# A change to a kernel

A Trainium2 kernel in Tile for eight cores. Each change is traced through the code before it is run; then its result is given, and at the end why.

## The reference

~~~python
import numpy as np
import jax
import jax.numpy as jnp
def _softmax(x, axis=-1):
    return jax.nn.softmax(x, axis=axis)
def _gelu(x):
    return jax.nn.gelu(x, approximate=True)
def _silu(x):
    return jax.nn.silu(x)
def _sigmoid(x):
    return jax.nn.sigmoid(x)
def _layernorm(x, axis=-1, eps=1e-05):
    m = jnp.mean(x, axis=axis, keepdims=True)
    v = jnp.var(x, axis=axis, keepdims=True)
    return (x - m) / jnp.sqrt(v + eps)
def _scatter_add(tgt, idx, src, axis=0):
    return tgt.at[idx].add(src)
def _segment_sum(src, seg, n):
    return jax.ops.segment_sum(src, seg, n)
kernel_name = 'mk_macaron_d1_jaxref_r4_4761e6'
def setup_float32(seed: int=0):
    np.random.seed(seed)
    _w = jnp.asarray
    def _L0_attn_setup():
        import jax, jax.numpy as jnp
        import numpy as np
        H = 256
        B_SZ = 4
        L = 512
        key = jax.random.key(0)
        ks = jax.random.split(key, 7)
        s_in = 1.0 / np.sqrt(H)
        x = jax.random.normal(ks[0], (B_SZ, L, H), dtype=jnp.float32)
        W_proj = jax.random.uniform(ks[1], (4 * H, H), minval=-s_in, maxval=s_in, dtype=jnp.float32)
        W_delta = jax.random.uniform(ks[2], (H, H), minval=-s_in, maxval=s_in, dtype=jnp.float32)
        b_delta = jax.random.uniform(ks[3], (H,), minval=-s_in, maxval=s_in, dtype=jnp.float32)
        A = 0.02 * jax.random.normal(ks[4], (1, 1, H), dtype=jnp.float32)
        Bp = 0.02 * jax.random.normal(ks[5], (1, H, 1), dtype=jnp.float32)
        D = jnp.ones((1,), dtype=jnp.float32)
        return {'x': x, 'W_proj': W_proj, 'A': A, 'Bp': Bp, 'D': D, 'W_delta': W_delta, 'b_delta': b_delta}
    _L0_attn_in = _L0_attn_setup()
    def _L0_ffn_setup():
        import math
        import jax, jax.numpy as jnp
        import numpy as np
        CAPACITY_FACTOR = 1.25
        key = jax.random.key(0)
        ks = jax.random.split(key, 5)
        B, S, H, F, E = (4, 1024, 256, 256, 32)
        scale_in = 1.0 / math.sqrt(H)
        scale_mid = 1.0 / math.sqrt(F)
        return {'x': jax.random.normal(ks[0], (B, S, H), dtype=jnp.float32), 'w_router': jax.random.normal(ks[1], (H, E), dtype=jnp.float32) * scale_in, 'w_gate': jax.random.normal(ks[2], (E, H, F), dtype=jnp.float32) * scale_in, 'w_up': jax.random.normal(ks[3], (E, H, F), dtype=jnp.float32) * scale_in, 'w_down': jax.random.normal(ks[4], (E, F, H), dtype=jnp.float32) * scale_mid}
    _L0_ffn_in = _L0_ffn_setup()
    _d = {'L0_attn_x': _L0_attn_in['x'], 'L0_attn_W_proj': _L0_attn_in['W_proj'], 'L0_attn_A': _L0_attn_in['A'], 'L0_attn_Bp': _L0_attn_in['Bp'], 'L0_attn_D': _L0_attn_in['D'], 'L0_attn_W_delta': _L0_attn_in['W_delta'], 'L0_attn_b_delta': _L0_attn_in['b_delta'], 'L0_ffn_w_router': _L0_ffn_in['w_router'], 'L0_ffn_w_gate': _L0_ffn_in['w_gate'], 'L0_ffn_w_up': _L0_ffn_in['w_up'], 'L0_ffn_w_down': _L0_ffn_in['w_down']}
    _x0 = _d['L0_attn_x']
    _d['L0_attn_x'] = jax.random.normal(jax.random.fold_in(jax.random.key(0), 1), (8, 2048, 256), dtype=_x0.dtype)
    del _x0
    return _d
def reference_float32(L0_attn_x, L0_attn_W_proj, L0_attn_A, L0_attn_Bp, L0_attn_D, L0_attn_W_delta, L0_attn_b_delta, L0_ffn_w_router, L0_ffn_w_gate, L0_ffn_w_up, L0_ffn_w_down):
    def _L0_attn_ref(x, W_proj, A, Bp, D, W_delta, b_delta):
        import jax, jax.numpy as jnp
        import numpy as np
        H = 256
        B_SZ = 4
        L = 512
        h = x.shape[-1]
        proj = x @ W_proj.T
        delta, Bs, Cs, residual = jnp.split(proj, 4, axis=-1)
        delta = jax.nn.softplus(delta @ W_delta.T + b_delta)
        A1 = A[0, 0]
        B1 = Bp[0, :, 0]
        dA = jnp.exp(delta * A1) * B1
        dB = jnp.cumsum(delta * B1, axis=1)
        uC = jnp.sum(x * Cs, axis=1, keepdims=True)
        Csum = jnp.sum(Cs, axis=1, keepdims=True)
        y = dA * uC + dB * Csum
        return y + residual * D
    def _L0_ffn_ref(x, w_router, w_gate, w_up, w_down):
        import math
        import jax, jax.numpy as jnp
        import numpy as np
        CAPACITY_FACTOR = 1.25
        B, S, H = x.shape
        E = w_gate.shape[0]
        T = B * S
        C = int(math.ceil(CAPACITY_FACTOR * T / E))
        xt = x.reshape(T, H)
        logits = xt @ w_router
        probs = jax.nn.softmax(logits, axis=-1)
        top1 = jnp.argmax(probs, axis=-1)
        gate = jnp.take_along_axis(probs, top1[:, None], axis=1)[:, 0]
        onehot = jax.nn.one_hot(top1, E, dtype=jnp.int32)
        pos = jnp.cumsum(onehot, axis=0)[jnp.arange(T), top1] - 1
        accepted = pos < C
        slot = jnp.where(accepted, top1 * C + pos, E * C)
        buf = jnp.zeros((E * C + 1, H), dtype=x.dtype).at[slot].set(xt)
        buf = buf[:E * C].reshape(E, C, H)
        g = jnp.einsum('ech,ehf->ecf', buf, w_gate)
        u = jnp.einsum('ech,ehf->ecf', buf, w_up)
        y = jnp.einsum('ecf,efh->ech', jax.nn.silu(g) * u, w_down)
        out_tok = y.reshape(E * C, H)[jnp.clip(slot, 0, E * C - 1)]
        out_tok = jnp.where(accepted[:, None], out_tok * gate[:, None], 0.0)
        return (xt + out_tok).reshape(B, S, H)
    x = L0_attn_x
    x = x + 0.5 * _L0_ffn_ref(_layernorm(x, axis=-1), L0_ffn_w_router, L0_ffn_w_gate, L0_ffn_w_up, L0_ffn_w_down)
    x = x + _L0_attn_ref(_layernorm(x, axis=-1), L0_attn_W_proj, L0_attn_A, L0_attn_Bp, L0_attn_D, L0_attn_W_delta, L0_attn_b_delta)
    x = x + 0.5 * _L0_ffn_ref(_layernorm(x, axis=-1), L0_ffn_w_router, L0_ffn_w_gate, L0_ffn_w_up, L0_ffn_w_down)
    return x
_drawn_inputs = setup_float32
def setup_float32(seed=0):
    import zlib
    import numpy as np
    out = dict(_drawn_inputs(seed))
    spreads = {}
    factors = {}
    for name, (base, spread) in spreads.items():
        noise = np.random.default_rng([zlib.crc32(name.encode()), seed]).standard_normal(out[name].shape)
        drawn = base * np.exp(spread * noise) if base else spread * noise
        out[name] = jnp.asarray(drawn.astype(out[name].dtype))
    for name, factor in factors.items():
        out[name] = (out[name] * factor).astype(out[name].dtype)
    return out
def setup_inputs():
    return {k: jnp.asarray(v).astype(jnp.bfloat16) for k, v in setup_float32(0).items()}
def reference(**inputs):
    out = reference_float32(**{k: v.astype(jnp.float32) for k, v in inputs.items()})
    return jax.tree.map(lambda v: v.astype(jnp.bfloat16), out)
~~~

## The kernel

This version passes the check below.

~~~python
import contextlib
import numpy as np
from concourse import mybir, bass
from concourse.libnrt import (
    PhysicalAddress,
    get_dma_mask_from_physical,
    logical_to_physical_core_id,
)
dt = mybir.dt
AF = mybir.ActivationFunctionType
ALU = mybir.AluOpType
AX = mybir.AxisListType
P, H, E, NT, L = 128, 256, 32, 16, 2048
NG, GT = 4, 4
CAP = 640
OV = 15
NB = 48
EPS = 1e-5
F32, BF, I32 = dt.float32, dt.bfloat16, dt.int32
ET = mybir.EngineType
def input_shard_spec():
    return {"L0_attn_x": (("core_a", "core_b", "hbm"), None, None)}
class K:
    pass
LNEXP = "natural_log_exp_and_others"
def load_consts(k):
    nc, cp = k.nc, k.cp
    ident = np.eye(P, dtype=np.float32)
    tri = np.triu(np.ones((P, P), np.float32), 1)
    rev = np.tile((E - np.arange(E)).astype(np.float32), (P, 1))
    pidx = np.arange(P, dtype=np.float32)[:, None]
    oio = np.tile(np.arange(OV, dtype=np.float32), (P, 1))
    eio = np.tile(np.arange(E, dtype=np.float32), (P, 1))
    packed = np.concatenate([ident, tri, rev, pidx, oio, eio], 1)
    c = nc.inline_tensor(np.ascontiguousarray(packed), "kconst")
    ct = cp.tile([P, packed.shape[1]], F32, name="ct")
    nc.scalar.dma_start(out=ct[:], in_=c[:, :])
    k.identf = ct[:, 0:P]
    k.rev = ct[:, 2 * P : 2 * P + E]
    k.pidx = ct[:, 2 * P + E : 2 * P + E + 1]
    q = 2 * P + E + 1
    k.oio = ct[:, q : q + OV]
    k.eio = ct[:, q + OV : q + OV + E]
    k.ident = cp.tile([P, P], BF, name="ident")
    nc.vector.tensor_copy(k.ident[:], ct[:, 0:P])
    k.tri = cp.tile([P, P], BF, name="tri")
    nc.vector.tensor_copy(k.tri[:], ct[:, P : 2 * P])
    k.ones = cp.tile([P, 512], BF, name="ones")
    nc.vector.memset(k.ones[:], 1.0)
    k.zero = cp.tile([P, GT * E], BF, name="zero")
    nc.vector.memset(k.zero[:], 0.0)
    k.nhalf = cp.tile([P, GT], F32, name="nhalf")
    nc.vector.memset(k.nhalf[:], -0.5)
    k.eps = cp.tile([P, 1], F32, name="eps")
    nc.vector.memset(k.eps[:], EPS)
    before = np.zeros((8, P, 8), np.float32)
    for r in range(8):
        before[r, :, :r] = 1.0
    btab = nc.inline_tensor(before, "kbefore")
    k.before = cp.tile([P, 8], F32, name="before")
    pid = nc.sync.partition_id()
    nc.sync.dma_start(
        out=k.before[:],
        in_=btab[bass.ds(pid, 1), :, :].rearrange("a p r -> (a p) r"),
    )
    wr = cp.tile([P, 2, E], BF, name="wr")
    nc.scalar.dma_start(
        out=wr[:], in_=k.ins["L0_ffn_w_router"].rearrange("(k p) e -> p k e", p=P)
    )
    k.wr = wr
def sp_dma(k, out, in_):
    d = k.nc.sync.dma_start(out=out, in_=in_)
    if k.sp_last is not None:
        after(k, d, k.sp_last)
    k.sp_last = d
def load_expert_weights(k, q):
    for e0 in (4 * q, 4 * q + 2):
        es = slice(e0, e0 + 2)
        for kk in range(2):
            rows = slice(kk * P, (kk + 1) * P)
            for s, name in ((2 * kk, "L0_ffn_w_gate"), (2 * kk + 1, "L0_ffn_w_up"), (4 + kk, "L0_ffn_w_down")):
                sp_dma(k, k.W[:, es, s, :], k.ins[name][es, rows, :].rearrange("e p f -> p e f"))
def load_blocks(k, f, q):
    xrows = f.xbuf[:, :].rearrange("(e r) h -> r e h", r=L)
    if q == 0:
        f.xbs = [k.sp.tile([P, 16, H], BF, name=n) for n in ("xlT", "dl")]
    sp_dma(k, f.xbs[q // 4][:, 4 * (q % 4) : 4 * (q % 4) + 4, :], xrows[0:P, 4 * q : 4 * q + 4, :])
def after(k, inst, prev):
    k.tc.add_manual_dep(
        inst.ins,
        prev.ins.name,
        mybir.DependencyInfo(mybir.DependencyClass.NoSync, mybir.DependencyReason.DATA),
        reason="phase order",
    )
def layernorm_group(k, src, g, dst, f=None):
    nc, sp = k.nc, k.sp
    st = sp.tile([P, GT, 6], F32, name="ln_st")
    mv = sp.tile([P, GT, 2], F32, name="ln_mv")
    for j in range(GT):
        nc.vector.bn_stats(st[:, j, :], src[:, g * GT + j, :])
        nc.vector.bn_aggr(mv[:, j, :], st[:, j, :])
    rstd = sp.tile([P, GT], F32, name="ln_rstd")
    ve = sp.tile([P, GT], F32, name="ln_ve")
    if f is None:
        nc.vector.tensor_scalar(ve[:], mv[:, :, 1], EPS, None, ALU.add)
        k.pows.append(nc.gpsimd.tensor_tensor(rstd[:], ve[:], k.nhalf[:], ALU.pow))
    else:
        ln = nc.scalar.activation(ve[:], mv[:, :, 1], AF.Ln, bias=k.eps[:])
        if k.behind is not None:
            after(k, ln, k.behind)
        nc.scalar.activation(rstd[:], ve[:], AF.Exp, scale=-0.5)
    nb = sp.tile([P, GT], F32, name="ln_nb")
    nc.vector.scalar_tensor_tensor(nb[:], mv[:, :, 0], -1.0, rstd[:], ALU.mult, ALU.mult)
    for j in range(GT):
        if j:
            nc.scalar.activation(
                dst[:, g * GT + j, 0:H],
                src[:, g * GT + j, :],
                AF.Identity,
                bias=nb[:, j : j + 1],
                scale=rstd[:, j : j + 1],
            )
        else:
            nc.vector.tensor_scalar(
                dst[:, g * GT + j, 0:H],
                src[:, g * GT + j, :],
                rstd[:, j : j + 1],
                nb[:, j : j + 1],
                ALU.mult,
                ALU.add,
            )
    if f is not None:
        ts = slice(g * GT, (g + 1) * GT)
        nc.vector.tensor_scalar(f.hs[:, ts], rstd[:], 0.5, 1.0, ALU.mult, ALU.add)
        nc.vector.tensor_scalar(f.hb[:, ts], nb[:], 0.5, None, ALU.mult)
def transpose_group(k, src, g, dst):
    nc = k.nc
    tp = k.pp.tile([P, 2, GT, P], BF, name="pA")
    for kk in range(2):
        for j in range(GT):
            nc.tensor.transpose(tp[:, kk, j, :], src[:, g * GT + j, kk * P : (kk + 1) * P], k.ident[:])
    nc.scalar.copy(dst, tp[:].rearrange("p k j t -> p k (j t)"))
def ffn_front_group(k, f, g):
    nc, sp = k.nc, k.sp
    layernorm_group(k, f.src, g, f.xn, f)
    xnT = sp.tile([P, 2, GT * P], BF, name="xnT")
    transpose_group(k, f.xn, g, xnT[:])
    lg = k.pp.tile([P, GT, E], F32, name="pB")
    for j in range(GT):
        for kk in range(2):
            nc.tensor.matmul(
                lg[:, j, :], lhsT=xnT[:, kk, j * P : (j + 1) * P], rhs=k.wr[:, kk, :], start=kk == 0, stop=kk == 1
            )
    ts = slice(g * GT, (g + 1) * GT)
    mx = sp.tile([P, GT], F32, name="mx")
    nc.vector.tensor_reduce(mx[:], lg[:], AX.X, ALU.max)
    nc.vector.tensor_tensor(f.ds[:, ts, :], lg[:], mx[:].unsqueeze(2).to_broadcast([P, GT, E]), ALU.subtract)
    sc = sp.tile([P, GT, E], F32, name="sc")
    revb = k.rev.unsqueeze(1).to_broadcast([P, GT, E])
    nc.vector.scalar_tensor_tensor(sc[:], f.ds[:, ts, :], 0.0, revb, ALU.is_equal, ALU.mult)
    nc.vector.tensor_reduce(f.fi[:, ts], sc[:], AX.X, ALU.max)
    nc.vector.tensor_tensor(
        f.oh[:, ts, :], revb, f.fi[:, ts].unsqueeze(2).to_broadcast([P, GT, E]), ALU.is_equal
    )
    rk = k.pp.tile([P, GT, E], F32, name="pC")
    oh = f.oh
    t0 = g * GT
    nc.tensor.matmul(
        rk[:].rearrange("p j e -> p (j e)"),
        lhsT=k.ident[:],
        rhs=k.zero[:],
        start=True,
        stop=False,
    )
    for t in range(t0):
        nc.tensor.matmul(
            rk[:],
            lhsT=k.ones[:, 0:P],
            rhs=oh[:, t, :].unsqueeze(1).to_broadcast([P, GT, E]),
            start=False,
            stop=False,
            skip_group_check=True,
        )
    for j in range(1, GT):
        for jj in range(j):
            nc.tensor.matmul(
                rk[:, j, :],
                lhsT=k.ones[:, 0:P],
                rhs=oh[:, t0 + jj, :],
                start=False,
                stop=False,
                skip_group_check=True,
            )
    nc.tensor.matmul(
        rk[:].rearrange("p j e -> p (j e)"),
        lhsT=k.tri[:],
        rhs=oh[:, ts, :].rearrange("p j e -> p (j e)"),
        start=False,
        stop=True,
    )
    rs = sp.tile([P, GT, E], F32, name="rs")
    nc.vector.tensor_tensor(rs[:], rk[:], oh[:, ts, :], ALU.mult)
    nc.vector.tensor_reduce(f.rank[:, ts], rs[:], AX.X, ALU.add)
    row = sp.tile([P, GT], F32, name="row")
    nc.vector.scalar_tensor_tensor(row[:], f.fi[:, ts], -float(L), f.rank[:, ts], ALU.mult, ALU.add)
    nc.vector.tensor_scalar(f.ri[:, ts], row[:], float(E * L), None, ALU.add)
    for j in range(GT):
        sc_i = nc.gpsimd.indirect_dma_start(
            out=f.xbuf[:, :],
            out_offset=bass.IndirectOffsetOnAxis(ap=f.ri[:, t0 + j : t0 + j + 1], axis=0),
            in_=f.xn[:, t0 + j, :],
            in_offset=None,
        )
        key = f"scatter{f.i}"
        k.tc.declare_no_dep(sc_i.ins, group=key, reason="each token has a row of its own")
        k.tc.add_to_no_dep_group(key, sc_i.ins)
def ffn_probs(k, f):
    nc, sp = k.nc, k.sp
    ex = sp.tile([P, NT, E], F32, name="sel")
    nc.scalar.activation(ex[:], f.ds[:], AF.Exp)
    se = sp.tile([P, NT], F32, name="se")
    nc.vector.tensor_reduce(se[:], ex[:], AX.X, ALU.add)
    f.gt = sp.tile([P, NT], F32, name="gt")
    nc.vector.reciprocal(f.gt[:], se[:])
def ffn_counts(k, f):
    nc, sp = k.nc, k.sp
    cnt = sp.tile([P, E], F32, name="cnt")
    cps = k.pp.tile([P, E], F32, name="pB")
    for t in range(NT):
        nc.tensor.matmul(cps[:], lhsT=k.ones[:, 0:P], rhs=f.oh[:, t, :], start=t == 0, stop=t == NT - 1)
    nc.vector.tensor_copy(cnt[:], cps[:])
    f.cnt = cnt
    every = sp.tile([P, 8, E], F32, name="every")
    with k.tc.collective(replica_groups=[list(range(8))], shared_outs=[every[:]], sems=1) as cc:
        inc = cc.remote_dma_broadcast_einops(every[:], cnt[:], remote_sem=cc.sems[0], repeat="R p e -> S p R e")
        cc.wait_inc(cc.sems[0], inc, acquire=[every[:]])
    f.every = every
def ffn_accept(k, f):
    nc, sp = k.nc, k.sp
    prv = sp.tile([P, 8, E], F32, name="prv")
    nc.vector.tensor_tensor(prv[:], f.every[:], k.before[:].unsqueeze(2).to_broadcast([P, 8, E]), ALU.mult)
    prior = sp.tile([P, E], F32, name="prior")
    nc.vector.tensor_reduce(prior[:], prv[:].rearrange("p r e -> p e r"), AX.X, ALU.add)
    room = sp.tile([P, E], F32, name="room")
    nc.vector.tensor_scalar(room[:], prior[:], -1.0, float(CAP), ALU.mult, ALU.add)
    f.na = sp.tile([P, E], F32, name=f"na{f.i}")
    nc.vector.scalar_tensor_tensor(f.na[:], room[:], 0.0, f.cnt[:], ALU.max, ALU.min)
def ffn_map(k, f, na):
    nc, sp = k.nc, k.sp
    c1 = sp.tile([P, E], I32, name="c1")
    nc.vector.tensor_scalar(c1[:], na[:], 127.0, None, ALU.add)
    c2 = sp.tile([P, E], I32, name="c2")
    nc.vector.tensor_scalar(c2[:], c1[:], 7, None, ALU.arith_shift_right)
    nb = sp.tile([P, E], F32, name="nb")
    nc.vector.tensor_scalar(nb[:], c2[:], -float(f.skip), 0.0, ALU.add, ALU.max)
    cum = sp.tile([P, E], F32, name="cum")
    nc.vector.tensor_tensor_scan(cum[:], k.ones[:, 0:E], nb[:], 0.0, ALU.mult, ALU.add)
    bb = sp.tile([P, E], F32, name=f"bb{f.i}")
    nc.vector.tensor_tensor(bb[:], cum[:], nb[:], ALU.subtract)
    f.tot = sp.tile([P, 1], I32, name=f"tot{f.i}")
    nc.vector.tensor_copy(f.tot[:], cum[:, E - 1 : E])
    def col(name):
        return sp.tile([P, 1], F32, name=name)
    done, eo, bo, no = sp.tile([P, E], F32, name="done"), col("eo"), col("bo"), col("no")
    nc.vector.scalar_tensor_tensor(done[:], cum[:], k.pidx, k.ones[:, 0:E], ALU.is_le, ALU.mult, accum_out=eo[:])
    dm = sp.tile([P, E], F32, name="dm")
    nc.vector.scalar_tensor_tensor(dm[:], done[:], 1.0, nb[:], ALU.mult, ALU.mult, accum_out=bo[:])
    dn = sp.tile([P, E], F32, name="dn")
    nc.vector.scalar_tensor_tensor(dn[:], k.eio, eo[:], na[:], ALU.is_equal, ALU.mult, accum_out=no[:])
    jo = col("jo")
    nc.vector.tensor_scalar(jo[:], k.pidx, bo[:], float(f.skip), ALU.subtract, ALU.add)
    vals = sp.tile([P, 3], F32, name="vals")
    nc.vector.scalar_tensor_tensor(vals[:, 0:1], eo[:], float(E), eo[:], ALU.is_lt, ALU.mult)
    nc.vector.scalar_tensor_tensor(vals[:, 1:2], eo[:], float(E), jo[:], ALU.is_lt, ALU.mult)
    lm = col("lm")
    nc.vector.scalar_tensor_tensor(lm[:], vals[:, 1:2], -float(P), no[:], ALU.mult, ALU.add)
    lm2 = col("lm2")
    nc.vector.tensor_scalar(lm2[:], lm[:], -1.0, 0.0, ALU.add, ALU.max)
    nc.vector.tensor_scalar(vals[:, 2:3], lm2[:], 127.0, None, ALU.min)
    dgv = sp.tile([P, 3, NB], BF, name="dgv")
    nc.vector.tensor_tensor(
        dgv[:],
        k.ident[:, 0:NB].unsqueeze(1).to_broadcast([P, 3, NB]),
        vals[:].unsqueeze(2).to_broadcast([P, 3, NB]),
        ALU.mult,
    )
    mp = k.pp.tile([P, 3, NB], F32, name="pB")
    nc.tensor.matmul(
        mp[:].rearrange("p a o -> p (a o)"),
        lhsT=k.ones[:, 0:P],
        rhs=dgv[:].rearrange("p a o -> p (a o)"),
        start=True,
        stop=True,
    )
    f.oe = sp.tile([P, NB], I32, name=f"oe{f.i}")
    nc.vector.tensor_copy(f.oe[:], mp[:, 0, :])
    i1 = sp.tile([P, NB], F32, name="i1")
    nc.vector.tensor_scalar(i1[:], mp[:, 2, :], k.pidx, None, ALU.min)
    i2 = sp.tile([P, NB], F32, name="i2")
    nc.vector.scalar_tensor_tensor(i2[:], mp[:, 1, :], float(P), i1[:], ALU.mult, ALU.add)
    f.orow = sp.tile([P, NB], I32, name=f"orow{f.i}")
    nc.vector.scalar_tensor_tensor(f.orow[:], mp[:, 0, :], float(L), i2[:], ALU.mult, ALU.add)
    f.bb = bb
def ffn_slots(k, f):
    nc, sp = k.nc, k.sp
    ohf = f.oh
    def pick(v, name):
        sel = sp.tile([P, NT, E], F32, name="sel")
        nc.vector.tensor_tensor(sel[:], ohf[:], v[:].unsqueeze(1).to_broadcast([P, NT, E]), ALU.mult)
        o = sp.tile([P, NT], F32, name=name)
        nc.vector.tensor_reduce(o[:], sel[:], AX.X, ALU.add)
        return o
    nt = pick(f.na, "nt")
    ob = pick(f.bb, "ob")
    acc = sp.tile([P, NT], F32, name="acc")
    nc.vector.tensor_tensor(acc[:], f.rank[:], nt[:], ALU.is_lt)
    b = sp.tile([P, NT], F32, name="sb")
    nc.vector.tensor_scalar(b[:], ob[:], float(P), float(P * (E - 1) * f.skip), ALU.mult, ALU.add)
    if f.skip:
        first = sp.tile([P, NT], F32, name="first")
        nc.vector.tensor_scalar(first[:], f.rank[:], float(P), None, ALU.is_lt)
        a = sp.tile([P, NT], F32, name="sa")
        nc.vector.tensor_scalar(a[:], f.fi[:], -float(P), float(P * E), ALU.mult, ALU.add)
        d = sp.tile([P, NT], F32, name="sd")
        nc.vector.tensor_tensor(d[:], a[:], b[:], ALU.subtract)
        nc.vector.tensor_tensor(d[:], d[:], first[:], ALU.mult)
        nc.vector.tensor_tensor(b[:], d[:], b[:], ALU.add)
    nc.vector.tensor_tensor(b[:], b[:], f.rank[:], ALU.add)
    f.slot = sp.tile([P, NT], I32, name=f"slot{f.i}")
    nc.vector.tensor_tensor(f.slot[:], b[:], acc[:], ALU.mult)
    gt = f.gt
    f.gate = sp.tile([P, NT], F32, name=f"gate{f.i}")
    nc.vector.scalar_tensor_tensor(f.gate[:], acc[:], 0.5, gt[:], ALU.mult, ALU.mult)
def ffn_experts(k, f):
    nc, sp, W = k.nc, k.sp, k.W
    yrows = f.ybuf[:, :].rearrange("(b p) h -> p b h", p=P)
    yos = [sp.tile([P, 16, H], BF, name=n) for n in ("cs", "xl")]
    for q in range(8):
        xb = f.xbs[q // 4][:, 4 * (q % 4) : 4 * (q % 4) + 4, :]
        yo = yos[q // 4][:, 4 * (q % 4) : 4 * (q % 4) + 4, :]
        for hf in range(2):
            e0 = 4 * q + 2 * hf
            tp = k.pp.tile([P, 2, 2, P], BF, name="pA")
            for b in range(2):
                for kk in range(2):
                    nc.tensor.transpose(tp[:, kk, b, :], xb[:, 2 * hf + b, kk * P : (kk + 1) * P], k.ident[:])
            xT = sp.tile([P, 2, 2, P], BF, name="xT")
            nc.vector.tensor_copy(xT[:], tp[:])
            gp = k.pp.tile([P, 2, 2, P], F32, name="pB")
            up = k.pp.tile([P, 2, 2, P], F32, name="pC")
            for dst, s in ((gp, 0), (up, 1)):
                for b in range(2):
                    for j in range(2):
                        for kk in range(2):
                            nc.tensor.matmul(
                                dst[:, b, j, :],
                                lhsT=W[:, e0 + b, 2 * kk + s, j * P : (j + 1) * P],
                                rhs=xT[:, kk, b, :],
                                start=kk == 0,
                                stop=kk == 1,
                            )
            si = sp.tile([P, 2, 2, P], BF, name="si")
            nc.scalar.activation(si[:], gp[:], AF.Silu)
            hT = sp.tile([P, 2, 2, P], BF, name="hT")
            nc.vector.tensor_tensor(hT[:], up[:], si[:], ALU.mult)
            yp = k.pp.tile([P, 2, H], F32, name="pD")
            for b in range(2):
                for j in range(2):
                    nc.tensor.matmul(
                        yp[:, b, :], lhsT=hT[:, b, j, :], rhs=W[:, e0 + b, 4 + j, :], start=j == 0, stop=j == 1
                    )
            ev = nc.scalar.copy(yo[:, 2 * hf : 2 * hf + 2, :], yp[:])
        nc.sync.dma_start(out=yrows[:, 4 * q : 4 * q + 4, :], in_=yo)
        if q % 2 == 1:
            ts = slice(q // 2 * GT, (q // 2 + 1) * GT)
            for t in range(ts.start, ts.stop):
                bs = nc.gpsimd.tensor_scalar(
                    f.base[:, t, :], f.src[:, t, :], f.hs[:, t : t + 1], f.hb[:, t : t + 1], ALU.mult, ALU.add
                )
                k.tc.add_manual_dep(
                    bs.ins,
                    ev.ins.name,
                    mybir.DependencyInfo(mybir.DependencyClass.NoSync, mybir.DependencyReason.DATA),
                    reason="phase order",
                )
def ffn_blocks(k, f, few, more):
    n = k.nc.values_load(f.tot[0:1, 0:1], min_val=0, max_val=E + OV)
    with k.tc.If(n > few) as cmp:
        blocks_unit(k, f, range(0, more))
        with k.tc.If(n > more):
            blocks_unit(k, f, range(more, OV if f.skip else E + OV))
    if few:
        with cmp.Else():
            blocks_unit(k, f, range(0, few))
def blocks_unit(k, f, todo):
    nc, sp, W = k.nc, k.sp, k.W
    ev, xb, xT, hh = {}, {}, {}, {}
    def head(o):
        ev[o] = nc.tensor.value_load(f.oe[0:1, o : o + 1], min_val=0, max_val=E - 1)
        xb[o] = k.yg.tile([P, H], BF, name="yg")
        nc.gpsimd.indirect_dma_start(
            out=xb[o][:],
            out_offset=None,
            in_=f.xbuf[:, :],
            in_offset=bass.IndirectOffsetOnAxis(ap=f.orow[:, o : o + 1], axis=0),
        )
    def first(o):
        tp = k.pp.tile([P, 2, P], BF, name="pA")
        for kk in range(2):
            nc.tensor.transpose(tp[:, kk, :], xb[o][:, kk * P : (kk + 1) * P], k.ident[:])
        xT[o] = sp.tile([P, 2, P], BF, name="xT")
        nc.vector.tensor_copy(xT[o][:], tp[:])
    def second(o):
        gu = k.pp.tile([P, 2, H], F32, name="pB")
        for kk in range(2):
            nc.tensor.matmul(
                gu[:],
                lhsT=xT[o][:, kk, :],
                rhs=W[:, bass.ds(ev[o], 1), 2 * kk : 2 * kk + 2, :].rearrange("p a c f -> p (a c) f"),
                start=kk == 0,
                stop=kk == 1,
            )
        si = sp.tile([P, H], BF, name="si")
        nc.scalar.activation(si[:], gu[:, 0, :], AF.Silu)
        hh[o] = sp.tile([P, H], BF, name="hho")
        nc.vector.tensor_tensor(hh[o][:], gu[:, 1, :], si[:], ALU.mult)
    def third(o):
        tp2 = k.pp.tile([P, 2, P], BF, name="pC")
        for kk in range(2):
            nc.tensor.transpose(tp2[:, kk, :], hh[o][:, kk * P : (kk + 1) * P], k.ident[:])
        hT = sp.tile([P, 2, P], BF, name="hT")
        nc.scalar.copy(hT[:], tp2[:])
        yp = k.pp.tile([P, H], F32, name="pD")
        for j in range(2):
            nc.tensor.matmul(
                yp[:],
                lhsT=hT[:, j, :],
                rhs=W[:, bass.ds(ev[o], 1), 4 + j, :].rearrange("p a f -> p (a f)"),
                start=j == 0,
                stop=j == 1,
            )
        yo = k.yo4.tile([P, H], BF, name="yo4")
        nc.vector.tensor_copy(yo[:], yp[:])
        row = (E * f.skip + o) * P
        (nc.gpsimd if f.skip else nc.sync).dma_start(out=f.ybuf[row : row + P, :], in_=yo[:])
    todo = list(todo)
    m, ahead = len(todo), 6
    for o in todo[:ahead]:
        head(o)
    for i in range(m + 2):
        if i < m:
            first(todo[i])
        if 0 <= i - 1 < m:
            second(todo[i - 1])
        if 0 <= i - 2 < m:
            third(todo[i - 2])
        if i + ahead < m:
            head(todo[i + ahead])
def ffn_gather_group(k, f, g):
    f.yg = getattr(f, "yg", {})
    for t in range(g * GT, (g + 1) * GT):
        f.yg[t] = k.yg.tile([P, H], BF, name="yg")
        ld = k.nc.gpsimd.indirect_dma_start(
            out=f.yg[t][:],
            out_offset=None,
            in_=f.ybuf[:, :],
            in_offset=bass.IndirectOffsetOnAxis(ap=f.slot[:, t : t + 1], axis=0),
        )
        if f.skip and g > 1:
            after(k, ld, k.pows[g - 2])
def ffn_combine_group(k, f, g, dst, make_base):
    nc = k.nc
    for t in range(g * GT, (g + 1) * GT):
        if make_base:
            bs = nc.scalar.activation(
                f.base[:, t, :], f.src[:, t, :], AF.Identity, bias=f.hb[:, t : t + 1], scale=f.hs[:, t : t + 1]
            )
        nc.vector.scalar_tensor_tensor(
            dst(t), f.yg[t][:], f.gate[:, t : t + 1], f.base[:, t, :], ALU.mult, ALU.add
        )
def attn_weights(k):
    nc, sp, cp, ins = k.nc, k.sp, k.cp, k.ins
    wp = ins["L0_attn_W_proj"]
    wall = sp.tile([P, 6, H], BF, name="cs")
    for i, r0 in enumerate((0, 512, 768)):
        nc.scalar.dma_start(
            out=wall[:, 2 * i : 2 * i + 2, :], in_=wp[r0 : r0 + H, :].rearrange("(c p) h -> p c h", p=P)
        )
    wd = sp.tile([P, 2, H], BF, name="dl")
    nc.scalar.dma_start(out=wd[:], in_=ins["L0_attn_W_delta"].rearrange("(c p) h -> p c h", p=P))
    vecs = sp.tile([P, 3, 2], BF, name="vecs")
    with nc.allow_non_contiguous_dma(reason="256-element vectors"):
        nc.scalar.dma_start(out=vecs[:, 0, :], in_=ins["L0_attn_A"].rearrange("a b (c p) -> p (a b c)", p=P))
        nc.scalar.dma_start(out=vecs[:, 1, :], in_=ins["L0_attn_Bp"].rearrange("a (c p) b -> p (a b c)", p=P))
        nc.scalar.dma_start(out=vecs[:, 2, :], in_=ins["L0_attn_b_delta"].rearrange("(c p) -> p c", p=P))
        dv = sp.tile([P, 1], BF, name="dv")
        nc.scalar.dma_start(out=dv[:], in_=ins["L0_attn_D"][:].unsqueeze(0).to_broadcast([P, 1]))
    k.vec = cp.tile([P, 3, 2], F32, name="vec")
    nc.vector.tensor_copy(k.vec[:], vecs[:])
    dvf = sp.tile([P, 1], F32, name="dvf")
    nc.vector.tensor_copy(dvf[:], dv[:])
    def tr(src):
        tp = k.pp.tile([P, 2, H], BF, name="pA")
        for c in range(2):
            for kk in range(2):
                nc.tensor.transpose(tp[:, kk, c * P : (c + 1) * P], src[:, c, kk * P : (kk + 1) * P], k.ident[:])
        return tp
    tp = tr(wd)
    wdT = sp.tile([P, 2, H], BF, name="xlT")
    nc.vector.tensor_copy(wdT[:], tp[:])
    tp = tr(wall[:, 2:4, :])
    k.wcT = cp.tile([P, 2, H], BF, name="wcT")
    nc.vector.tensor_copy(k.wcT[:], tp[:])
    k.wc = cp.tile([P, 2, H], BF, name="wc")
    nc.vector.tensor_copy(k.wc[:], wall[:, 2:4, :])
    tp = tr(wall[:, 4:6, :])
    k.wrT = cp.tile([P, 2, H], BF, name="wrT")
    nc.vector.tensor_scalar(k.wrT[:], tp[:], dvf[:], None, ALU.mult)
    wf = k.pp.tile([P, 2, H], F32, name="pB")
    for kk in range(2):
        for m in range(2):
            nc.tensor.matmul(
                wf[:, kk, :], lhsT=wall[:, m, kk * P : (kk + 1) * P], rhs=wdT[:, m, :], start=m == 0, stop=m == 1
            )
    k.wfT = cp.tile([P, 2, H], BF, name="wfT")
    nc.vector.tensor_copy(k.wfT[:], wf[:])
def attn_front_group(k, a, g):
    nc, sp = k.nc, k.sp
    layernorm_group(k, k.res, g, a.xl)
    transpose_group(k, a.xl, g, a.xlT[:, :, g * 512 : (g + 1) * 512])
    for c in range(2):
        for j in range(GT):
            t = g * GT + j
            nc.tensor.matmul(
                a.G[c][:, 0 : H + 1],
                lhsT=a.xl[:, t, c * P : (c + 1) * P],
                rhs=a.xl[:, t, 0 : H + 1],
                start=t == 0,
                stop=t == NT - 1,
            )
    for c in range(2):
        z = k.pp.tile([P, 512], F32, name="pB")
        for kk in range(2):
            nc.tensor.matmul(
                z[:],
                lhsT=k.wfT[:, kk, c * P : (c + 1) * P],
                rhs=a.xlT[:, kk, g * 512 : (g + 1) * 512],
                start=kk == 0,
                stop=kk == 1,
            )
        part = sp.tile([P, 1], F32, name="dsum")
        a.softplus = nc.scalar.activation(
            a.dl[:, c, g * 512 : (g + 1) * 512],
            z[:],
            AF.Softplus,
            bias=k.vec[:, 2, c : c + 1],
            accum_out=part[:],
        )
        nc.vector.tensor_tensor_scan(
            a.cs[:, c, g * 512 : (g + 1) * 512],
            k.ones[:, 0:512],
            a.dl[:, c, g * 512 : (g + 1) * 512],
            0.0 if g == 0 else a.last[c],
            ALU.mult,
            ALU.add,
        )
        if g == 0:
            a.last[c] = part[:]
        else:
            tot = sp.tile([P, 1], F32, name="dtot")
            nc.vector.tensor_tensor(tot[:], a.last[c], part[:], ALU.add)
            a.last[c] = tot[:]
def attn_middle(k, a):
    nc, sp = k.nc, k.sp
    a.ex = sp.tile([P, 2, L], BF, name="x")
    pre = nc.scalar.preload_act_table_set(LNEXP)
    after(k, pre, a.softplus)
    for hf in range(2):
        for c in range(2):
            k.behind = nc.scalar.activation(
                a.ex[:, c, hf * 1024 : (hf + 1) * 1024],
                a.dl[:, c, hf * 1024 : (hf + 1) * 1024],
                AF.Exp,
                scale=k.vec[:, 0, c : c + 1],
            )
            after(k, k.behind, pre)
    s = sp.tile([P, 2], F32, name="ssum")
    uc = sp.tile([P, 2], F32, name="uc")
    junk = sp.tile([P, H], F32, name="prv")
    for c in range(2):
        nc.vector.tensor_copy(s[:, c : c + 1], a.G[c][:, H : H + 1])
    for c in range(2):
        nc.vector.scalar_tensor_tensor(
            junk[:], a.G[c][:, 0:H], 1.0, k.wc[:, c, :], ALU.mult, ALU.mult, accum_out=uc[:, c : c + 1]
        )
    sh = sp.tile([P, 2, 2], BF, name="sh")
    nc.vector.tensor_copy(sh[:, 0, :], s[:])
    nc.vector.tensor_tensor(sh[:, 1, :], s[:], sh[:, 0, :], ALU.subtract)
    cp_ = k.pp.tile([P, 2], F32, name="pD")
    for c in range(2):
        for kk in range(2):
            for w in range(2):
                nc.tensor.matmul(
                    cp_[:, c : c + 1],
                    lhsT=k.wcT[:, kk, c * P : (c + 1) * P],
                    rhs=sh[:, w, kk : kk + 1],
                    start=kk == 0 and w == 0,
                    stop=kk == 1 and w == 1,
                )
    sc = sp.tile([P, 2, 2], F32, name="scal")
    nc.vector.tensor_tensor(sc[:, 0, :], uc[:], k.vec[:, 1, :], ALU.mult)
    nc.vector.tensor_tensor(sc[:, 1, :], cp_[:], k.vec[:, 1, :], ALU.mult)
    a.dg = sp.tile([P, 2, 2, P], BF, name="dg")
    for w in range(2):
        for c in range(2):
            nc.vector.tensor_scalar(a.dg[:, w, c, :], k.identf, sc[:, w, c : c + 1], None, ALU.mult)
def attn_out_tile(k, a, t):
    nc = k.nc
    o = k.pp.tile([P, H], F32, name="pD")
    cols = slice(t * P, (t + 1) * P)
    nc.tensor.matmul(o[:], lhsT=a.xlT[:, 0, cols], rhs=k.wrT[:, 0, :], start=True, stop=False)
    for c in range(2):
        hc = slice(c * P, (c + 1) * P)
        for w, src in enumerate((a.ex, a.cs)):
            nc.tensor.matmul(
                o[:, hc], lhsT=src[:, c, cols], rhs=a.dg[:, w, c, :], start=False, stop=False, skip_group_check=True
            )
    nc.tensor.matmul(
        o[:], lhsT=a.xlT[:, 1, cols], rhs=k.wrT[:, 1, :], start=False, stop=True
    )
    nc.vector.tensor_tensor(k.res[:, t, :], o[:], k.res[:, t, :], ALU.add)
def send_group(k, cc, g, ot, gath):
    tc = k.tc
    for arm in tc.SwitchCoreId([ET.Pool], n=256):
        me = arm.logical % 8
        first = arm.logical - me
        phys = [logical_to_physical_core_id(first + r, arm.node_id_4, trn_type="TRN2") for r in range(8)]
        masks = [get_dma_mask_from_physical(phys[r], phys[0]) for r in range(8)]
        if me == 0:
            if g == 0:
                cc.wait_entry_barrier(synchronizes=k.shared)
            cc.wait_inc(cc.sems[g], sum(popcount(m) for m in masks[1:]), acquire=[gath[:, :, :]])
        else:
            pa = PhysicalAddress.from_phys(phys[0])
            cc.remote_dma(
                out_ap=gath[me - 1].rearrange("(t p) h -> p t h", p=P),
                in_ap=ot[:, g * GT : (g + 1) * GT, :],
                remote_sem=cc.sems[g],
                pid=pa.pnc,
                routing_id=pa.rid,
                dma_engine_mask=masks[me],
            )
def popcount(m):
    return bin(m).count("1")
def make_ffn(k, i, skip, src, base):
    f = K()
    nc, sp = k.nc, k.sp
    f.i, f.skip, f.src, f.base = i, skip, src, base
    f.xn = sp.tile([P, NT, H], BF, name="xn")
    f.ds = sp.tile([P, NT, E], F32, name="ds")
    f.oh = sp.tile([P, NT, E], BF, name="oh")
    f.fi = sp.tile([P, NT], F32, name="fi")
    f.rank = sp.tile([P, NT], F32, name="rank")
    f.ri = sp.tile([P, NT], I32, name=f"ri{i}")
    f.hs = sp.tile([P, NT], F32, name="hs")
    f.hb = sp.tile([P, NT], F32, name="hb")
    f.xbuf, f.ybuf = k.xbuf, k.ybuf
    return f
def kernel(tc, ins, outs):
    nc = tc.nc
    k = K()
    k.nc, k.tc, k.ins = nc, tc, ins
    out = outs[0]
    with (
        tc.sbuf_pool(name="const", bufs=1) as cp,
        tc.sbuf_pool(name="work", bufs=1) as sp1,
        tc.sbuf_pool(name="rot", bufs=2) as sp2,
        tc.sbuf_pool(name="gathered", bufs=8) as yg,
        tc.sbuf_pool(name="results", bufs=4) as yo4,
        tc.tile_pool(name="psum", bufs=2, space=bass.MemoryType.PSUM) as pp,
    ):
        class SP:
            rot = {
                "xb", "yo", "xT", "si", "hT", "xbo", "xTo", "sio", "hho", "hTo", "yoo", "yg",
                "ln_st", "ln_nb", "ln_hs", "ln_hb", "ln_mv", "ln_ve", "ln_rstd", "mx", "sc", "rs", "row", "ri",
            }
            seen = 0
            def tile(self, shape, dtype, name):
                if name in ("dsum", "dtot"):
                    SP.seen += 1
                    name = f"{name}{SP.seen}"
                return (sp2 if name in self.rot else sp1).tile(shape, dtype, name=name)
        k.cp, k.sp, k.pp, k.yg, k.yo4 = cp, SP(), pp, yg, yo4
        k.sp_last = None
        x = sp1.tile([P, NT, H], BF, name="x")
        xsrc = ins["L0_attn_x"][0].rearrange("(t p) h -> p t h", p=P)
        for g in range(NG):
            sp_dma(k, x[:, g * GT : (g + 1) * GT, :], xsrc[:, g * GT : (g + 1) * GT, :])
        k.xbuf = nc.dram_tensor("xbuf", [E * L, H], BF)
        k.ybuf = nc.dram_tensor("ybuf", [(E + OV) * P, H], BF)
        nc.scalar.preload_act_table_set(LNEXP)
        load_consts(k)
        zt = sp1.tile([P, 8, H], BF, name="xl")
        nc.vector.memset(zt[:], 0.0)
        for q in range(4):
            sp_dma(k, k.xbuf[:, :].rearrange("(e r) h -> r e h", r=L)[0:P, 8 * q : 8 * q + 8, :], zt[:])
        k.W = cp.tile([P, E, 6, H], BF, name="W")
        k.res = sp1.tile([P, NT, H], F32, name="res")
        k.behind = None
        k.pows = []
        f1 = make_ffn(k, 1, 1, x, k.res)
        for g in range(NG):
            ffn_front_group(k, f1, g)
        attn_weights(k)
        for q in range(5):
            load_expert_weights(k, q)
        for q in range(4):
            load_blocks(k, f1, q)
        for q in range(5, 8):
            load_expert_weights(k, q)
            if q < 7:
                load_blocks(k, f1, 2 * q - 6)
                load_blocks(k, f1, 2 * q - 5)
        ffn_counts(k, f1)
        ffn_map(k, f1, f1.cnt)
        ffn_blocks(k, f1, 0, 4)
        ffn_probs(k, f1)
        ffn_experts(k, f1)
        ffn_accept(k, f1)
        ffn_slots(k, f1)
        a = K()
        a.xl = sp1.tile([P, NT, H + 2], BF, name="xl")
        nc.vector.memset(a.xl[:, :, H : H + 2], 1.0)
        a.xlT = sp1.tile([P, 2, L], BF, name="xlT")
        a.dl = sp1.tile([P, 2, L], BF, name="dl")
        a.cs = sp1.tile([P, 2, L], BF, name="cs")
        a.last = [None, None]
        a.G = [k.pp.tile([P, 512], F32, name="pC") for _ in range(2)]
        for g in range(NG):
            if g == 0:
                ffn_gather_group(k, f1, 0)
            if g + 1 < NG:
                ffn_gather_group(k, f1, g + 1)
            ffn_combine_group(k, f1, g, lambda t: k.res[:, t, :], False)
            attn_front_group(k, a, g)
        attn_middle(k, a)
        f3 = make_ffn(k, 3, 0, k.res, k.res)
        for g in range(NG):
            for j in range(GT):
                attn_out_tile(k, a, g * GT + j)
            ffn_front_group(k, f3, g)
        ffn_counts(k, f3)
        ffn_probs(k, f3)
        ffn_accept(k, f3)
        ffn_map(k, f3, f3.na)
        ffn_blocks(k, f3, 8, 16)
        ffn_slots(k, f3)
        ot = sp1.tile([P, NT, H], BF, name="xl")
        gath = [nc.dram_tensor(f"gath{g}", [7, GT * P, H], BF) for g in range(NG)]
        k.shared = [t[:, :, :] for t in gath]
        pid = nc.sync.partition_id()
        with tc.collective(replica_groups=[list(range(8))], shared_outs=[t[:, :, :] for t in gath], sems=NG) as cc:
            ffn_gather_group(k, f3, 0)
            for g in range(NG):
                if g + 1 < NG:
                    ffn_gather_group(k, f3, g + 1)
                ffn_combine_group(k, f3, g, lambda t: ot[:, t, :], True)
                send_group(k, cc, g, ot, gath[g])
                rows = slice(g * GT * P, (g + 1) * GT * P)
                with tc.If(pid == 0):
                    nc.sync.dma_start(
                        out=out[0, rows, :].rearrange("(t p) h -> p t h", p=P), in_=ot[:, g * GT : (g + 1) * GT, :]
                    )
                    nc.sync.dma_start(out=out[1:8, rows, :], in_=gath[g][:, :, :])
~~~

## The check

Each version is built for the chip and then run in the instruction-level simulator with its race detector on. The run must end, and the outputs must be finite and agree with the reference within bounds. A version can fail by a data race, a semaphore race, a deadlock, NaN or inf, wrong values, a read of memory that it has not written, or a refusal by the build. The simulator fills memory that was never written with NaN and refuses most reads of bytes that still belong to an earlier tile. Tile gives a tile its slot at its first write; tiles of one tag take their slots in the order in which the code first writes them, while other ready work may be reordered; a deadlock over slots is found when the kernel is built.

## Change 1, to the kernel above

~~~diff
--- before.py
+++ after.py
@@ -217,7 +217,7 @@
 def ffn_probs(k, f):
     nc, sp = k.nc, k.sp
     ex = sp.tile([P, NT, E], F32, name="sel")
-    nc.scalar.activation(ex[:], f.ds[:], AF.Exp)
+    f.ex_last = nc.scalar.activation(ex[:], f.ds[:], AF.Exp)
     se = sp.tile([P, NT], F32, name="se")
     nc.vector.tensor_reduce(se[:], ex[:], AX.X, ALU.add)
     f.gt = sp.tile([P, NT], F32, name="gt")
@@ -301,6 +301,9 @@
     f.orow = sp.tile([P, NB], I32, name=f"orow{f.i}")
     nc.vector.scalar_tensor_tensor(f.orow[:], mp[:, 0, :], float(L), i2[:], ALU.mult, ALU.add)
     f.bb = bb
+def ffn_slot_tiles(k, f):
+    f.slot = k.sp.tile([P, NT], I32, name=f"slot{f.i}")
+    f.gate = k.sp.tile([P, NT], F32, name=f"gate{f.i}")
 def ffn_slots(k, f):
     nc, sp = k.nc, k.sp
     ohf = f.oh
@@ -326,10 +329,8 @@
         nc.vector.tensor_tensor(d[:], d[:], first[:], ALU.mult)
         nc.vector.tensor_tensor(b[:], d[:], b[:], ALU.add)
     nc.vector.tensor_tensor(b[:], b[:], f.rank[:], ALU.add)
-    f.slot = sp.tile([P, NT], I32, name=f"slot{f.i}")
     nc.vector.tensor_tensor(f.slot[:], b[:], acc[:], ALU.mult)
     gt = f.gt
-    f.gate = sp.tile([P, NT], F32, name=f"gate{f.i}")
     nc.vector.scalar_tensor_tensor(f.gate[:], acc[:], 0.5, gt[:], ALU.mult, ALU.mult)
 def ffn_experts(k, f):
     nc, sp, W = k.nc, k.sp, k.W
@@ -383,16 +384,16 @@
                     mybir.DependencyInfo(mybir.DependencyClass.NoSync, mybir.DependencyReason.DATA),
                     reason="phase order",
                 )
-def ffn_blocks(k, f, few, more):
+def ffn_blocks(k, f, few, more, also=None):
     n = k.nc.values_load(f.tot[0:1, 0:1], min_val=0, max_val=E + OV)
     with k.tc.If(n > few) as cmp:
-        blocks_unit(k, f, range(0, more))
+        blocks_unit(k, f, range(0, more), also)
         with k.tc.If(n > more):
             blocks_unit(k, f, range(more, OV if f.skip else E + OV))
     if few:
         with cmp.Else():
-            blocks_unit(k, f, range(0, few))
-def blocks_unit(k, f, todo):
+            blocks_unit(k, f, range(0, few), also)
+def blocks_unit(k, f, todo, also=None):
     nc, sp, W = k.nc, k.sp, k.W
     ev, xb, xT, hh = {}, {}, {}, {}
     def head(o):
@@ -456,6 +457,8 @@
             third(todo[i - 2])
         if i + ahead < m:
             head(todo[i + ahead])
+        if i == 2 and also is not None:
+            also()
 def ffn_gather_group(k, f, g):
     f.yg = getattr(f, "yg", {})
     for t in range(g * GT, (g + 1) * GT):
@@ -475,6 +478,7 @@
             bs = nc.scalar.activation(
                 f.base[:, t, :], f.src[:, t, :], AF.Identity, bias=f.hb[:, t : t + 1], scale=f.hs[:, t : t + 1]
             )
+            after(k, bs, f.ex_last)
         nc.vector.scalar_tensor_tensor(
             dst(t), f.yg[t][:], f.gate[:, t : t + 1], f.base[:, t, :], ALU.mult, ALU.add
         )
@@ -556,32 +560,34 @@
             bias=k.vec[:, 2, c : c + 1],
             accum_out=part[:],
         )
-        nc.vector.tensor_tensor_scan(
-            a.cs[:, c, g * 512 : (g + 1) * 512],
-            k.ones[:, 0:512],
-            a.dl[:, c, g * 512 : (g + 1) * 512],
-            0.0 if g == 0 else a.last[c],
-            ALU.mult,
-            ALU.add,
-        )
+        if g + 1 < NG:
+            attn_scan(k, a, g, c)
+        else:
+            a.end = list(a.last)
         if g == 0:
             a.last[c] = part[:]
         else:
             tot = sp.tile([P, 1], F32, name="dtot")
             nc.vector.tensor_tensor(tot[:], a.last[c], part[:], ALU.add)
             a.last[c] = tot[:]
+def attn_scan(k, a, g, c):
+    k.nc.vector.tensor_tensor_scan(
+        a.cs[:, c, g * 512 : (g + 1) * 512],
+        k.ones[:, 0:512],
+        a.dl[:, c, g * 512 : (g + 1) * 512],
+        0.0 if g == 0 else (a.last if g + 1 < NG else a.end)[c],
+        ALU.mult,
+        ALU.add,
+    )
 def attn_middle(k, a):
     nc, sp = k.nc, k.sp
     a.ex = sp.tile([P, 2, L], BF, name="x")
     pre = nc.scalar.preload_act_table_set(LNEXP)
     after(k, pre, a.softplus)
-    for hf in range(2):
+    for lo, hi in ((0, 512), (512, 1024), (1024, L)):
         for c in range(2):
             k.behind = nc.scalar.activation(
-                a.ex[:, c, hf * 1024 : (hf + 1) * 1024],
-                a.dl[:, c, hf * 1024 : (hf + 1) * 1024],
-                AF.Exp,
-                scale=k.vec[:, 0, c : c + 1],
+                a.ex[:, c, lo:hi], a.dl[:, c, lo:hi], AF.Exp, scale=k.vec[:, 0, c : c + 1]
             )
             after(k, k.behind, pre)
     s = sp.tile([P, 2], F32, name="ssum")
@@ -614,6 +620,8 @@
     for w in range(2):
         for c in range(2):
             nc.vector.tensor_scalar(a.dg[:, w, c, :], k.identf, sc[:, w, c : c + 1], None, ALU.mult)
+    for c in range(2):
+        attn_scan(k, a, NG - 1, c)
 def attn_out_tile(k, a, t):
     nc = k.nc
     o = k.pp.tile([P, H], F32, name="pD")
@@ -639,13 +647,14 @@
         if me == 0:
             if g == 0:
                 cc.wait_entry_barrier(synchronizes=k.shared)
-            cc.wait_inc(cc.sems[g], sum(popcount(m) for m in masks[1:]), acquire=[gath[:, :, :]])
+            for r in range(1, 8):
+                cc.wait_inc(cc.sems[7 * g + r - 1], popcount(masks[r]), acquire=[gath[r - 1][:, :]])
         else:
             pa = PhysicalAddress.from_phys(phys[0])
             cc.remote_dma(
-                out_ap=gath[me - 1].rearrange("(t p) h -> p t h", p=P),
+                out_ap=gath[me - 1][:, :].rearrange("(t p) h -> p t h", p=P),
                 in_ap=ot[:, g * GT : (g + 1) * GT, :],
-                remote_sem=cc.sems[g],
+                remote_sem=cc.sems[7 * g + me - 1],
                 pid=pa.pnc,
                 routing_id=pa.rid,
                 dma_engine_mask=masks[me],
@@ -676,7 +685,7 @@
         tc.sbuf_pool(name="work", bufs=1) as sp1,
         tc.sbuf_pool(name="rot", bufs=2) as sp2,
         tc.sbuf_pool(name="gathered", bufs=8) as yg,
-        tc.sbuf_pool(name="results", bufs=4) as yo4,
+        tc.sbuf_pool(name="results", bufs=8) as yo4,
         tc.tile_pool(name="psum", bufs=2, space=bass.MemoryType.PSUM) as pp,
     ):
         class SP:
@@ -727,6 +736,7 @@
         ffn_probs(k, f1)
         ffn_experts(k, f1)
         ffn_accept(k, f1)
+        ffn_slot_tiles(k, f1)
         ffn_slots(k, f1)
         a = K()
         a.xl = sp1.tile([P, NT, H + 2], BF, name="xl")
@@ -753,13 +763,13 @@
         ffn_probs(k, f3)
         ffn_accept(k, f3)
         ffn_map(k, f3, f3.na)
-        ffn_blocks(k, f3, 8, 16)
-        ffn_slots(k, f3)
+        ffn_slot_tiles(k, f3)
+        ffn_blocks(k, f3, 8, 16, lambda: ffn_slots(k, f3))
         ot = sp1.tile([P, NT, H], BF, name="xl")
-        gath = [nc.dram_tensor(f"gath{g}", [7, GT * P, H], BF) for g in range(NG)]
-        k.shared = [t[:, :, :] for t in gath]
-        pid = nc.sync.partition_id()
-        with tc.collective(replica_groups=[list(range(8))], shared_outs=[t[:, :, :] for t in gath], sems=NG) as cc:
+        gath = [[nc.dram_tensor(f"gath{g}_{r}", [GT * P, H], BF) for r in range(1, 8)] for g in range(NG)]
+        k.shared = [t[:, :] for row in gath for t in row]
+        pid = nc.partition_id()
+        with tc.collective(replica_groups=[list(range(8))], shared_outs=k.shared, sems=7 * NG) as cc:
             ffn_gather_group(k, f3, 0)
             for g in range(NG):
                 if g + 1 < NG:
@@ -771,4 +781,5 @@
                     nc.sync.dma_start(
                         out=out[0, rows, :].rearrange("(t p) h -> p t h", p=P), in_=ot[:, g * GT : (g + 1) * GT, :]
                     )
-                    nc.sync.dma_start(out=out[1:8, rows, :], in_=gath[g][:, :, :])
+                    for r in range(1, 8):
+                        (nc.sync if r < 4 else nc.scalar).dma_start(out=out[r, rows, :], in_=gath[g][r - 1][:, :])
~~~

### Trace

1. The hunks in order.
 - `ffn_probs`: keeps the Exp instruction as `f.ex_last`.
 - `ffn_slot_tiles`: creates `f.slot` and `f.gate` ahead of `ffn_slots`.
 - `ffn_slots`: loses its two `tile` calls.
 - `ffn_blocks` and `blocks_unit`: take `also`, called at `i == 2`.
 - `ffn_combine_group`: adds a NoSync edge from `f.ex_last` to the base activation.
 - `attn_front_group`: scans only for g of 0 to 2; at g = 3 it saves `a.end`.
 - `attn_scan`: new helper that writes `a.cs`.
 - `attn_middle`: three Exp ranges, and two scans at its end.
 - `send_group`: semaphore `7 * g + r - 1` and one DRAM tensor per sender.
 - Pool `results`: bufs 4 to 8.
 - `kernel`: slot tiles before the blocks, `ffn_slots` as `also` for f3, 28 `gath` tensors, 28 semaphores, `nc.partition_id()`, and seven output DMAs per group.

2. `f.ex_last`: is it set before it is read? `ffn_probs(k, f3)` runs before the combine of f3, and only f3 passes `make_base` as True. Both instructions are on the scalar engine and the Exp comes first in the code. The edge points backward in program order, so it makes no cycle.

3. Slot tiles: who writes `f.slot` and `f.gate` before the gather and the combine read them? For f1, `ffn_slot_tiles` directly precedes `ffn_slots`, so nothing moves. For f3, few = 8 and more = 16. If n > 8, `blocks_unit(range(0, 16), also)` has m = 16 and i runs 0 to 17, so i = 2 is met once. Otherwise `range(0, 8)` runs i from 0 to 9 and meets i = 2 once. The nested `range(16, 47)` passes no `also`. Each core therefore writes both tiles exactly once, whichever arm it takes. The reads `f.oh`, `f.na`, `f.bb`, `f.rank` and `f.gt` all have writers before the If: `ffn_front_group`, `ffn_accept`, `ffn_map` and `ffn_probs`.

4. Temporaries of `ffn_slots` in two arms: `sel`, `nt`, `ob`, `acc` and `sb` have one slot each. `sel` last held `ex`, whose reader is the reduce in `ffn_probs`, before the If. Within `ffn_slots`, the second `pick` writes `sel` after the first reduce reads it, both on the vector engine and tracked. Each temporary's readers are in the same arm, so no use crosses from one arm into the other.

5. Exp ranges: (0, 512), (512, 1024) and (1024, 2048) cover the 2048 columns once for each c. The old halves covered the same columns, and `k.behind` still ends as the last Exp. This closes.

6. The scan split: does each scan start from the same value as before? `a.last[c]` must be the sum of groups 0 to g-1 when the scan of group g runs. Write S_c(m) for the sum of softplus over groups 0 to m.
 - g = 0: the scan starts from 0.0, then `a.last[c] = part[:]`, which is S_c(0).
 - g = 1: the helper reads `a.last[c]`, still S_c(0), because `attn_scan(k, a, g, c)` comes before the update. Then `a.last[c]` becomes S_c(1).
 - g = 2: the scan starts from S_c(1), and `a.last` ends as [S_0(2), S_1(2)].
 - g = 3, c = 0: the else arm runs `a.end = list(a.last)`, giving [S_0(2), S_1(2)]. Below it, `a.last[c] = tot[:]` makes `a.last[0]` equal to S_0(3).
 - g = 3, c = 1: the same line runs again, since it stands inside `for c in range(2)` at the depth of `if g == 0`. It now copies [S_0(3), S_1(2)].

7. Could the second copy still hold the old element 0? `list(a.last)` is a fresh copy of the current list, and element 0 was replaced one trip earlier by the view of a new tile. `SP.tile` appends a counter to `dtot`, so that tile is distinct and holds the sum with group 3 included. Nothing restores `a.end[0]`. In `attn_middle`, `attn_scan(k, a, NG - 1, 0)` has g + 1 = 4, not below NG, so it takes `a.end[0]`, which is S_0(3). The correct start is S_0(2). For c = 1 the start S_1(2) is correct.

8. Size of the error: every element of `a.cs[:, 0, 1536:2048]` is too high by the softplus sum over group 3. That is 512 values of roughly 0.7, about 355 in all. The right values there run from about 1,060 to 1,420, so the excess is about 25 to 33 percent. `attn_out_tile` for t = 12 to 15 multiplies `a.cs` by `a.dg[:, 1, 0, :]`, the product of `Bp` and Csum, and adds it to `k.res`. With Bp near 0.02 and Csum of order ten or more, the shift is tens to hundreds per element, in 128 of 256 columns of a quarter of the tokens on each core. It also enters the next layernorm and router. Everything stays finite, and nothing downstream removes the offset.

9. Does the deferred scan race? It writes `a.cs` before the `attn_out_tile` matmuls in program order, and its sources `a.dl` and `dtot` are tiles with tracked readers. Order is sound; only the initial value is wrong.

10. Gather: semaphore indices run from 0 (g = 0, r = 1) through 17 (g = 2, r = 4) to 27 (g = 3, r = 7), inside `sems=7 * NG`. Sender `me` uses `7 * g + me - 1` and receiver `r` waits on `7 * g + r - 1` for `popcount(masks[r])`, so each semaphore has one sender and one wait. Shapes are [512, 256] on both sides, and output row r reads `gath[g][r - 1]`. The scalar and sync queues both take DMAs.

11. Space: four more [P, H] bf16 slots add 4 * 512 = 2,048 bytes per partition. W takes 98,304 bytes, the other constants about 8 KiB, and the large work tiles about 70 KiB; the rotating pools are small. The total is far below the 208 KiB the Trainium skill's SBUF page calls usable.

12. Weighing: the only fault found is the second `a.end = list(a.last)`, which happens on every schedule and every core. It raises no error in the build or the race detector, and the values stay finite. The forecast is a run that ends, with outputs differing from the reference in the last quarter of the tokens.

Verdict before the run: it gives wrong values (chance of passing: 4 in 100).

### Result

The version gave wrong values.

~~~text
AssertionError: relative error 1.553515e-01 > 2e-2
assert 0.15535145958431645 < 0.02
~~~

## Trying a fix

Steps 6 and 7 found this fault. The relative error 1.553515e-01, over the bound 2e-2, fits `a.end` being recopied at c = 1 after `a.last[0]` gained group 3. The repair must supply both group-2 sums, so `a.end` is copied at c = 0 only.

~~~diff
--- before.py
+++ after.py
@@ -563,5 +563,5 @@
         if g + 1 < NG:
             attn_scan(k, a, g, c)
-        else:
+        elif c == 0:
             a.end = list(a.last)
         if g == 0:
~~~

At g = 3 and c = 0 neither element of `a.last` has been updated for group 3, so the single copy holds S_0(2) and S_1(2), the starts both deferred scans need. At c = 1 neither arm runs and the copy stays. No instruction, tile, semaphore or byte is added. The remaining risk is a second fault hidden behind the large error, perhaps in the slot work inside the arms or the split gather; both traced clean. Chance of passing: 90 in 100.

The patched version passed the check.

The run confirms that one copy of `a.last`, taken at c = 0, is enough: `a.end` now keeps both sums through group 2. The patch cures the fault and gives up no part of the change. Saving only the current column on each pass would mend the same place. The deferred scan, slot work and split gather passed together, not singly, and the patched version was not run on a chip.

## Why change 1 failed

The rule comes from the code: Python evaluates `list(a.last)` anew at each pass, so a copy holds whatever the list holds at that moment. Before the change each scan ran inline, ahead of the update of its own column, and needed no saved copy. The wrong tile is named in the program itself, so a chip would compute the same wrong sum (not run).

The trace in hindsight. Steps 6 and 7 decided it. The first result shows wrong values, and the patched version passes with only the condition on the copy changed.

Recounted: i runs 0 to 17 and 0 to 9; semaphore indices 0, 17 and 27 fit 28; four slots of 512 bytes are 2,048; W is 98,304 bytes. Two side remarks are wrong, and neither touches the verdict. Step 10 speaks of a receiver `r` that waits, but `r` numbers a sender: only core 0's arm has the `cc.wait_inc` calls, one for each sender, and each of them only announces a count, for which core 0's later read of that sender's `gath` tensor waits. Step 11 calls the space far below 208 KiB, but the printed tiles add up to roughly 200 KiB per partition, so it fits with only some 8 KiB to spare. The sizes in step 8 (softplus near 0.7, Csum of ten or more) were estimates that the message does not check element by element.

The slot tiles, the temporaries in two arms, the split semaphores and the space all remain in the patched version, and its pass raises nothing against them.

To carry over. When work is deferred past an update of a per-column running value, trace the saved copy through every pass of the loop that saves it: a whole-list copy made anew on every pass of the column loop picks up columns already updated.
